# Normalised multi-head attention plus a two-of-eight routed expert feed-forward layer

A Trainium2 kernel in raw Bass, and a series of changes to it. Each change is traced through the code, then its result is given.

The kernel walks groups `G`, two per head pair. Each group computes score blocks, row maxima and exponentials, transposes the probabilities of the group before, projects the next pair, and interleaves routing and expert work. `Queues.add` collects instructions per engine, and `close` sorts the vector and scalar queues of each group by `DVE_ORDER` and `ACT_ORDER`, while the other queues keep the order of the calls. `emit` turns every entry of `needs` into a semaphore wait ahead of the instruction, unless the queue has already waited for that value. The eight PSUM banks are handed out by `take`, which picks the smallest estimated `due`; `freed` names the last reader of a bank, and the next writer waits for it.

## The inputs

The reference program's inputs, by name, type and shape:

~~~text
L0_attn_x: float32 [16, 512, 128]
L0_attn_norm_scale: float32 [128]
L0_attn_wq: float32 [128, 16, 64]
L0_attn_wk: float32 [128, 16, 64]
L0_attn_wv: float32 [128, 16, 64]
L0_attn_w_out: float32 [16, 64, 128]
L0_attn_b_out: float32 [128]
L0_ffn_rw1: float32 [128, 512]
L0_ffn_rb1: float32 [512]
L0_ffn_rw2: float32 [512, 8]
L0_ffn_rb2: float32 [8]
L0_ffn_w1: float32 [8, 128, 512]
L0_ffn_b1: float32 [8, 512]
L0_ffn_w2: float32 [8, 512, 128]
L0_ffn_b2: float32 [8, 128]
~~~

## The kernel

This version passes the check below. Parts that the changes do not touch are left out, as marked.

~~~python
from contextlib import ExitStack
import numpy as np
import concourse.bass as bass
from concourse import mybir
F32 = mybir.dt.float32
F32R = mybir.dt.float32r
I32 = mybir.dt.int32
U32 = mybir.dt.uint32
ALU = mybir.AluOpType
ACT = mybir.ActivationFunctionType
AX = mybir.AxisListType
P = 128
D = 128
S = 512
H = 16
DH = 64
HP = H // 2
QT = S // P
E = 8
HID = 512
NC = HID // P
GB = 2 * HP
BIG = 1.0e30
ROW = 132
WARM = 16
WSPLIT = 24
PE_ORDER = [
    "S0 S1 T0 T1 kq T2 T3 inverse spread ahead attend experts route weighted".split(),
    "S0 S1 T1 T0 kq T3 T2 inverse spread attend ahead experts route weighted".split(),
]
DVE_ORDER = ["max0 inverse turn0 max1 turn1 low values sums side".split()] * 2
ACT_ORDER = [
    "exp00 turn0 high exp01 turn1 exp10 exp11 values side".split(),
    "turn0 exp00 exp01 high exp10 turn1 exp11 values side".split(),
]
PLAN = {
    -5: [("rows",)],
    -3: [("turn",)],
    -2: [("in",)],
    0: [("out",), ("h", 0), ("halves", 0), ("h", 1), ("halves", 1), ("h", 2), ("halves", 2), ("h", 3)],
    3: [("y",)],
    5: [("back",), ("add", 0), ("add", 1)],
}
OWN = {0: {-1: [("turn",)]}, -1: {2: [("y",)], 3: [("back",), ("add", 0), ("add", 1)]}}
AHEAD = {
    1: [("halves", 3)],
}
HOLD = {
    "S0": (0.9, 4.0), "S1": (0.7, 6.5), "T": (0.5, 1.6), "kq": (0.8, 1.8), "V": (0.8, 2.2), "PV": (3.6, 1.7),
    "R": (0.2, 2.3), "OP": (1.7, 0.5), "h1": (0.8, 3.7), "w2": (2.9, 1.3), "xg": (0.5, 3.9), "yT": (0.6, 5.1),
    "r1": (0.8, 3.7), "hT": (0.6, 0.4), "xT": (0.5, 3.7), "oT": (0.5, 2.6), "other": (0.9, 1.3),
}
ORDERS = {"dve": DVE_ORDER, "act": ACT_ORDER}
class Queues:
    def __init__(self):
        self.items = {"pe": [], "dve": [], "act": [], "pool": [], "sp": []}
        self.open = {k: [] for k in self.items}
        self.count = {}
        self.value = {}
    def add(self, engine, make, needs=(), name=None, step=1, sem=None, place="side"):
        key = None
        if name is not None:
            key = sem or (engine + "_" + name[0])
            self.count.setdefault(key, 0)
        self.open[engine].append((place, make, [n for n in needs if n is not None], name, key, step))
    def close(self, odd=0):
        for engine, waiting in self.open.items():
            order = ORDERS[engine][odd] if engine in ORDERS else ["side"]
            for place, make, needs, name, key, step in sorted(waiting, key=lambda w: order.index(w[0])):
                if key is not None:
                    self.count[key] += step
                    self.value[name] = (key, self.count[key])
                self.items[engine].append((make, needs, key, step))
            waiting.clear()
    def emit(self, engine, eng, sems):
        seen = {}
        for make, needs, key, step in self.items[engine]:
            for sem, value in (self.value[n] for n in needs):
                if seen.get(sem, 0) < value:
                    eng.wait_ge(sems[sem], value)
                    seen[sem] = value
            ins = make(eng)
            if key is not None:
                ins.then_inc(sems[key], step)
def block_kernel(nc, x, wq, wk, wv, wout, ns, bout, rw1, rb1, rw2, rb2, w1, w2, bias, ident, tri, consts, out):
    T = x.shape[0]
    NB = T // S
    GROUPS = NB * GB
    PAIRS = NB * HP
    REGION = T + S
    NT = (2 * T) // S + E - 1
    EARLY = NB // 2
    FIRST = EARLY * GB + 10
    LAST = NB - 1
    q = Queues()
    add = q.add
    with ExitStack() as ctx:
        def sb(name, shape, dt=F32, to=ctx):
            return to.enter_context(nc.sbuf_tensor(name, shape, dt))
        xin = sb("xin", [P, 3, QT, D])
        idn = sb("idn", [P, P])
        TRI = sb("TRI", [P, P])
        ONES = sb("ONES", [P, P])
        CON = sb("CON", [P, 3, QT * E])
        TILES = sb("TILES", [P, NT])
        WQ = sb("WQ", [P, 2, H * DH], F32R)
        WK = sb("WK", [P, 2, H * DH], F32R)
        WV = sb("WV", [P, 2, H * DH], F32R)
        WO = sb("WO", [P, HP, D])
        RB2 = sb("RB2", [P, 1])
        RB1 = sb("RB1", [P, NC])
        RB1H = sb("RB1H", [P, NC])
        NS = sb("NS", [P, 1])
        BO = sb("BO", [P, 1])
        HALF = sb("HALF", [P, 2 * QT])
        bn = sb("bn", [P, QT, 6])
        mv = sb("mv", [P, NB, QT, 2])
        sqi = sb("sqi", [P, 2 * QT])
        sqo = sb("sqo", [P, NB, 2 * QT])
        HR = sb("HR", [P, QT, D])
        PAD = sb("PAD", [P, QT, ROW])
        TOK = sb("TOK", [P, NB * QT], I32)
        HT = sb("HT", [P, 2, 2, S], F32R)
        V = sb("V", [P, QT, H * DH])
        QS = sb("QS", [P, 2, 2, S], F32R)
        KS = sb("KS", [P, 2, 2, S], F32R)
        PR = sb("PR", [P, 8, S])
        PT = sb("PT", [P, 4, QT, S])
        NM = sb("NM", [P, 8])
        junk = sb("junk", [1, 4])
        RS = sb("RS", [P, 2, 2, QT])
        RI = sb("RI", [P, 2, 32])
        RT = sb("RT", [P, 2, 32])
        RB = sb("RB", [P, 2, S])
        OT = sb("OT", [P, 4, S])
        acc = sb("acc", [P, QT, D])
        LG = sb("LG", [P, QT, E])
        gt = sb("gt", [P, 8, QT, E])
        gm = sb("gm", [P, 8, QT])
        PM = sb("PM", [P, 2, QT + 1, E])
        IDX = sb("IDX", [P, 2, 2, QT], U32)
        BIN = sb("BIN", [P, E, 16])
        BT = sb("BT", [P, 2, 16])
        IDW = sb("IDW", [P, 4, QT, 2])
# ... lines 145 to 148 left out
        REG = sb("REG", [1, 2 * NT + E], I32)
        with ExitStack() as routing:
            XQ = sb("XQ", [P, 2, QT, D], F32, routing)
            XR = sb("XR", [P, 2, 2, QT, ROW], F32, routing)
            XT = sb("XT", [P, 2, S], F32R, routing)
            R1 = sb("R1", [P, 2, HID], F32R, routing)
            R2 = sb("R2", [P, NC, 32], F32, routing)
            HS = sb("HS", [P, NC, S], F32, routing)
            TH = sb("TH", [P, 2, S], F32, routing)
            LG4 = sb("LG4", [P, S], F32, routing)
            RAW = sb("RAW", [P, 2, 512], F32, routing)
            SPL = sb("SPL", [P, 2, 2, 512], F32R, routing)
        E1 = sb("E1", [P, 2, 512], F32R)
        E2 = sb("E2", [P, 2, 512], F32R)
        XG = sb("XG", [P, 2, QT, ROW])
        X2 = sb("X2", [P, 2, S], F32R)
        HH = sb("HH", [P, NC, 2, S], F32R)
        ZZ = sb("ZZ", [P, 4, S])
        ZT = sb("ZT", [P, 2, S])
        YT = sb("YT", [P, S])
        YS = sb("YS", [P, 2, QT, D])
        l_rows = nc.dram_tensor("l_rows", (2, 2 * QT, P), F32, kind="Internal").ap()
        slots = nc.dram_tensor("slots", (E * REGION + (E - 1) * S, ROW), F32, kind="Internal").ap()
        w_tab = nc.dram_tensor("w_tab", (2, E, P, 2 * 512), F32, kind="Internal").ap()
        b_tab = nc.dram_tensor("b_tab", (E, P, 16), F32, kind="Internal").ap()
        pairs = [ctx.enter_context(nc.psum_tensor(f"pair{i}", [P, 2, 512], F32)) for i in range(4)]
# ... lines 175 to 178 left out
        def take(kind, choices):
            work, hold = HOLD.get(kind, HOLD["other"])
            c = min(choices, key=lambda c: max(due[k] for k in c))
            now[0] = max(now[0], *(due[k] for k in c)) + work
            for k in c:
                due[k] = now[0] + hold
            return c[0]
        def xbank(kind):
            return take(kind, [(k,) for k in range(8)])
        def pair_of_banks(t):
            return take("S%d" % (t % 2), [(k, k + 1) for k in range(0, 8, 2)])
        xv = x.rearrange("(b t p) d -> b p t d", t=QT, p=P)
        ov = out[0:T].rearrange("(b t p) d -> b p t d", t=QT, p=P)
        def load(name, dst, src):
            add("sp", lambda e: e.dma_start(dst, src), name=("load", name), step=16, sem="load_" + name)
        def load_x(b):
            if b < NB:
                add("sp", lambda e: e.dma_start(xin[:, b % 3], xv[b]), needs=[("st", b - 3)] if b >= 3 else [],
                    name=("x", b), step=16, sem=f"x_{b % 3}")
        def load_q(r):
            if r < NB:
                add("sp", lambda e: e.dma_start(XQ[:, r % 2], xv[r]), needs=[("xc", r - 2), ("bn", r - 2)] if r >= 2 else [],
                    name=("xq", r), step=16, sem=f"xq_{r % 2}")
        wk_s = PT[:, 2, 0:2].rearrange("p a b -> p (a b)")
        wq_s = PT[:, 2, 2:4].rearrange("p a b -> p (a b)")
        wv_s = PT[:, 3, 0:2].rearrange("p a b -> p (a b)")
        r1_s = PT[:, 3, 2]
        def three(e, ps, w, m):
            e.matmul(ps, w[1], m[0], start=True, stop=False)
            e.matmul(ps, w[0], m[1], start=False, stop=False)
            return e.matmul(ps, w[0], m[0], start=False, stop=True)
        def split_weights(name, src, dst, chunks, scale=1.0, on="pool"):
            for c in chunks:
                s = slice(c * 512, (c + 1) * 512)
# ... lines 213 to 221 left out
        def stage_raw(n):
            src = (w1 if n < E else w2)[:, n % E * 512:(n % E + 1) * 512]
            add("sp", lambda e: e.dma_start(RAW[:, n % 2], src), needs=[("slo", n - 2)] if n >= 2 else [],
                name=("raw", n), step=16, sem=f"raw_{n % 2}")
        def split_raw(n):
            r = n % 2
            old = ("tab", n - 2) if n >= 2 else None
            add("act", lambda e: e.copy(SPL[:, r, 0], RAW[:, r]), needs=[("raw", n), old], name=("shi", n))
            add("pool", lambda e: e.tensor_tensor(SPL[:, r, 1], RAW[:, r], SPL[:, r, 0], ALU.subtract),
                needs=[("shi", n), old], name=("slo", n))
        def store_split(n):
            add("sp", lambda e: e.dma_start(w_tab[n // E][n % E].rearrange("p (a c) -> p a c", a=2), SPL[:, n % 2].bitcast(F32)),
                needs=[("slo", n)], name=("tab", n), step=16, sem=f"tab_{n % 2}")
# ... lines 235 to 248 left out
        def first_rows():
            for t in range(QT):
                add("dve", lambda e, t=t: e.tensor_scalar(HR[:, t], xin[:, 0, t], mv[:, 0, t, 0:1], sqo[:, 0, QT + t:QT + t + 1],
                                                          ALU.subtract, ALU.mult),
                    needs=[("mv", 0), ("x", 0), ("pow", 0)], name=("hc", 0))
        def attention_rows(b):
            mean = mv[:, b, :, 0:1].to_broadcast(full)
            rr = sqo[:, b, QT:2 * QT].unsqueeze(2).to_broadcast(full)
            add("pool", lambda e: e.tensor_tensor(HR[:], xin[:, b % 3], mean, ALU.subtract),
                needs=[("mv", b), ("x", b), ("hT", b - 1) if b else None], name=("hc", b))
            add("pool", lambda e: e.tensor_tensor(HR[:], HR[:], rr, ALU.mult), needs=[("hc", b), ("pow", b)], name=("hr", b))
        def routed_rows(r):
            mean = mv[:, r, :, 0:1].to_broadcast(full)
            rx = sqo[:, r, 0:QT].unsqueeze(2).to_broadcast(full)
            a, c = (XR[:, r % 2, k, :, 0:D] for k in range(2))
            old = [("sc", r - 2), ("xT", r - 2)] if r >= 2 else []
            add("pool", lambda e: e.tensor_tensor(c, XQ[:, r % 2], mean, ALU.subtract), needs=[("mv", r), ("xq", r), *old],
                name=("xc", r))
# ... lines 267 to 272 left out
        def turn_h(b):
            bk = xbank("hT")
            def make(e):
                for t in range(QT):
                    m = e.transpose(bank[bk][:, t * P:(t + 1) * P], HR[:, t, :], idn[:])
                return m
            add("pe", make, needs=[("hr", b) if b else ("hc", 0), ("load", "id"), freed.get(bk)], name=("hT", b))
            old = [("V", b - 2, 1, QT - 1), ("q", b * HP - HP - 1)] if b >= 2 else []
            hi, lo = HT[:, b % 2, 0, :], HT[:, b % 2, 1, :]
            add("dve", lambda e: e.tensor_scalar(hi, bank[bk], NS[:], None, ALU.mult),
                needs=[("hT", b), ("load", "ns"), *old], name=("hTs", b, 0))
            add("dve", lambda e: e.scalar_tensor_tensor(lo, bank[bk], NS[:], hi, ALU.mult, ALU.subtract),
                needs=[("hTs", b, 0)], name=("hTs", b, 1))
            freed[bk] = ("hTs", b, 1)
        def turn_x(r):
            bk = xbank("xT")
            def make(e):
                for t in range(QT):
                    m = e.transpose(bank[bk][:, t * P:(t + 1) * P], XR[:, r % 2, 0, t, 0:D], idn[:])
                return m
            add("pe", make, needs=[("xr", r, 0), ("load", "id"), freed.get(bk)], name=("xT", r))
            old = [("r1", r - 1, NC - 1)] if r else []
            add("act", lambda e: e.copy(XT[:, 0, :], bank[bk]), needs=[("xT", r), *old], name=("xTs", r, 0))
            add("dve", lambda e: e.tensor_tensor(XT[:, 1, :], bank[bk], XT[:, 0, :], ALU.subtract),
                needs=[("xTs", r, 0), *old], name=("xTs", r, 1))
            freed[bk] = ("xTs", r, 1)
        def values(b, f, t):
            bk = xbank("V")
            h = [HT[:, b % 2, k, t * P:(t + 1) * P] for k in range(2)]
            w = [WV[:, k, f * 512:(f + 1) * 512] for k in range(2)]
            add("pe", lambda e: three(e, bank[bk], h, w), needs=[("hTs", b, 1), ("wlo", "wv", f), freed.get(bk)],
                name=("V", b, f, t))
            old = [("PV", b * HP - HP + 4 * f + 3)] if b else []
            dst = V[:, t, f * 512:(f + 1) * 512]
            if t % 2:
                add("act", lambda e: e.copy(dst, bank[bk]), needs=[("V", b, f, t), *old], name=("Vs", b, f, t), place="values")
            else:
                add("dve", lambda e: e.tensor_copy(dst, bank[bk]), needs=[("V", b, f, t), *old], name=("Vs", b, f, t), place="values")
            freed[bk] = ("Vs", b, f, t)
        def tiles_of(n, key):
            A = KS if key else QS
            return A[:, n % 2, 0, :], A[:, n % 2, 1, :]
        def project(n, key):
            b, p = divmod(n, HP)
            M, name = (WK, "k") if key else (WQ, "q")
            bk = xbank("kq")
            w = [M[:, k, p * P:(p + 1) * P] for k in range(2)]
            h = [HT[:, b % 2, k, :] for k in range(2)]
            add("pe", lambda e: three(e, bank[bk], w, h), needs=[("hTs", b, 1), ("wlo", "w" + name, p // 4), freed.get(bk)],
                name=(name, n))
            hi, lo = tiles_of(n, key)
            old = [("S", n - 2, QT - 1)] if n >= 2 else []
            add("act", lambda e: e.copy(hi, bank[bk]), needs=[(name, n), *old], name=(name + "hi", n), place="high")
            add("dve", lambda e: e.tensor_tensor(lo, bank[bk], hi, ALU.subtract), needs=[(name + "hi", n), *old],
                name=(name + "lo", n), place="low")
            freed[bk] = (name + "lo", n)
        def scores(n, t):
            bk = pair_of_banks(t)
            at[t % 2] = bk
            qh, ql = tiles_of(n, False)
            kh, kl = tiles_of(n, True)
            cols = slice(t * P, (t + 1) * P)
            half = [slice(0, DH), slice(DH, P)]
            def make(e):
                for k, (a, c) in enumerate(((qh, kl), (qh, kh), (ql, kh))):
                    for j in range(2):
                        m = e.matmul(bank[bk + j], a[half[j], cols], c[half[j], :], start=(k == 0), stop=(k == 2))
                return m
            add("pe", make, needs=[("qlo", n), ("klo", n), freed.get(bk), freed.get(bk + 1)], name=("S", n, t))
        at = [0, 0]
        def maxima(n, t):
            both = pairs[at[t % 2] // 2]
            add("dve", lambda e: e.tensor_reduce(NM[:, 2 * t:2 * t + 2], both[:], AX.X, ALU.max, negate=True),
                needs=[("S", n, t), ("exp", n - 1, t, 1) if n else None], name=("max", n, t), place=f"max{t % 2}")
        def probs(n, t, j):
            k = 2 * t + j
            bk = at[t % 2] + j
            add("act", lambda e: e.activation(PR[:, k, :], bank[bk], ACT.Exp, bias=NM[:, k:k + 1],
                                              accum_out=RS[:, n % 2, j, t:t + 1]),
                needs=[("max", n, t), ("T", n - 1, t, j) if n else ("warm",), ("ri", n - 2) if n >= 2 else None],
                name=("exp", n, t, j), place=f"exp{t % 2}{j}")
            freed[bk] = ("exp", n, t, j)
        def turn_probs(n, t, j):
            k = 2 * t + j
            bk = xbank("T")
            def make(e):
                for c in range(QT):
                    m = e.transpose(bank[bk][:, c * P:(c + 1) * P], PR[:, k, c * P:(c + 1) * P], idn[:])
                return m
            add("pe", make, needs=[("exp", n, t, j), freed.get(bk)], name=("T", n, t, j))
            dst = PT[:, n % 2 * 2 + j, :, t * P:(t + 1) * P]
            src = bank[bk].rearrange("p (c q) -> p c q", c=QT)
            old = [("PV", n - 2)] if n >= 2 else []
            if n == 1:
                old = [("wlo", "wk", 0), ("wlo", "wk", 1), ("wlo", "wq", 0), ("wlo", "wq", 1), ("wlo", "wv", 1), ("wlo", "r1", 0)]
            if j:
                add("act", lambda e: e.copy(dst, src), needs=[("T", n, t, j), *old], name=("PT", n, t, j), place=f"turn{t % 2}")
            else:
                add("dve", lambda e: e.tensor_copy(dst, src), needs=[("T", n, t, j), *old], name=("PT", n, t, j), place=f"turn{t % 2}")
            freed[bk] = ("PT", n, t, j)
        def weighted(n):
            b, p = divmod(n, HP)
            bk = xbank("PV")
            def make(e):
                for k in range(QT):
                    for j in range(2):
                        h = 2 * p + j
                        m = e.matmul(bank[bk][j * DH:(j + 1) * DH, :], V[:, k, h * DH:(h + 1) * DH],
                                     PT[:, n % 2 * 2 + j, k, :], start=(k == 0), stop=(k == QT - 1))
                return m
            add("pe", make, needs=[("PT", n, QT - 1, 0), ("PT", n, QT - 1, 1), ("Vs", b, p // 4, QT - 1), ("Vs", b, p // 4, QT - 2),
                                   freed.get(bk)], name=("PV", n))
            add("dve", lambda e: e.tensor_tensor(OT[:, n % 4, :], bank[bk], RB[:, n % 2, :], ALU.mult),
                needs=[("PV", n), ("RB", n), ("OP", (n - 4) | 1) if n >= 4 else None], name=("OT", n))
            freed[bk] = ("OT", n)
        def denominators(n):
            add("dve", lambda e: e.reciprocal(RI[:, n % 2, 0:2 * QT], RS[:, n % 2].rearrange("p h t -> p (h t)")),
                needs=[("exp", n, QT - 1, 1), ("rt", n - 2) if n >= 2 else ("ri0",)], name=("ri", n), place="inverse")
            if n < PAIRS - 1:
                add("dve", lambda e: e.transpose(RT[:, n % 2], RI[:, n % 2]),
                    needs=[("ri", n), ("rrow", n - 2) if n >= 2 else None], name=("rt", n), place="inverse")
        def spread(n):
            if n == PAIRS - 1:
                bk = xbank("R")
                wide = HR[:].rearrange("p t (h d) -> p t h d", h=2)
                add("dve", lambda e: e.tensor_copy(wide, RI[:, n % 2, 0:2 * QT].rearrange("p (h t) -> p t h", h=2).unsqueeze(3)
                                                   .to_broadcast([P, QT, 2, DH])),
                    needs=[("ri", n), ("hT", LAST)], name=("rw",))
                def make(e):
                    for t in range(QT):
                        m = e.transpose(bank[bk][:, t * P:(t + 1) * P], HR[:, t, :], idn[:])
                    return m
                add("pe", make, needs=[("rw",), freed.get(bk)], name=("R", n))
                add("dve", lambda e: e.tensor_copy(RB[:, n % 2, :], bank[bk]), needs=[("R", n), ("OT", n - 2)],
                    name=("RB", n), sem="last")
# ... lines 408 to 412 left out
            add("sp", lambda e: e.dma_start(RB[:, n % 2, :], l_rows[n % 2].rearrange("(h t) q -> h (t q)", h=2).unsqueeze(1)
                                            .to_broadcast([2, DH, S])),
                needs=[("rrow", n), ("OT", n - 2) if n >= 2 else None], name=("RB", n), step=16, sem=f"RB_{n % 2}")
        def project_out(n):
            b, p = divmod(n, HP)
            bk = xbank("OP")
            add("pe", lambda e: e.matmul(bank[bk], WO[:, p - 1, :], OT[:, (n - 1) % 4, :], start=True, stop=False),
                needs=[("OT", n - 1), ("load", "wo"), freed.get(bk)], name=("OPa", n))
            add("pe", lambda e: e.matmul(bank[bk], WO[:, p, :], OT[:, n % 4, :], start=False, stop=True),
                needs=[("OT", n)], name=("OP", n))
            dst = acc[:].rearrange("p t d -> p (t d)")
            if p == 1:
                add("dve", lambda e: e.tensor_scalar(dst, bank[bk], BO[:], None, ALU.add),
                    needs=[("OP", n), ("load", "bo"), ("oT", b - 1) if b else None], name=("acc", n), place="sums")
            else:
                add("dve", lambda e: e.tensor_tensor(dst, bank[bk], dst, ALU.add), needs=[("OP", n), ("acc", n - 2)],
                    name=("acc", n), place="sums")
            freed[bk] = ("acc", n)
        def finish(b):
            bk = xbank("oT")
            def make(e):
                for t in range(QT):
                    m = e.transpose(bank[bk][:, t * P:(t + 1) * P], acc[:, t, :], idn[:])
                return m
            add("pe", make, needs=[("acc", b * HP + HP - 1), freed.get(bk)], name=("oT", b))
            rows = xin[:, b % 3].rearrange("p t d -> p (t d)")
            if EARLY <= b < LAST:
                add("dve", lambda e: e.tensor_copy(rows, bank[bk]), needs=[("oT", b), ("hc", b)], name=("sum", b))
            else:
                add("dve", lambda e: e.tensor_tensor(rows, bank[bk], rows, ALU.add),
                    needs=[("oT", b), ("x", b), ("hc", b), ("again",) if b == LAST else None], name=("sum", b))
            freed[bk] = ("sum", b)
            if b < EARLY or b == LAST:
                add("sp", lambda e: e.dma_start(ov[b], xin[:, b % 3]), needs=[("sum", b)], name=("st", b), step=16,
                    sem=f"st_{b % 3}")
# ... lines 448 to 456 left out
        def chain():
            if adds:
                return [adds[-1]]
            return [("st", b) for b in range(EARLY - 3, EARLY)] + [("base",), ("spare_out",)]
        def router(r, c):
            bk = xbank("r1")
            w = [R1[:, k, c * P:(c + 1) * P] for k in range(2)]
            m = [XT[:, k, :] for k in range(2)]
            add("pe", lambda e: three(e, bank[bk], w, m), needs=[("xTs", r, 1), ("wlo", "r1", 0), freed.get(bk)],
                name=("r1", r, c))
            add("act", lambda e: e.activation(TH[:, c % 2, :], bank[bk], ACT.Tanh, bias=RB1H[:, c:c + 1], scale=0.5),
                needs=[("r1", r, c), ("rb1h",), ("hs", r, c - 2) if c >= 2 else (("hs", r - 1, c + 2) if r else None)],
                name=("th", r, c))
            add("act", lambda e: e.activation(HS[:, c, :], bank[bk], ACT.Identity, bias=RB1[:, c:c + 1]),
                needs=[("r1", r, c), ("load", "rb1"), ("lg", r - 1) if r else None], name=("hz", r, c))
            freed[bk] = ("hz", r, c)
            add("pool", lambda e: e.tensor_tensor(TH[:, c % 2, :], TH[:, c % 2, :], HS[:, c, :], ALU.mult),
# ... lines 474 to 476 left out
        def logits(r):
            bk = xbank("lg")
            def make(e):
                for c in range(NC):
                    m = e.matmul(bank[bk][32 * c:32 * c + 32, :], R2[:, c, :], HS[:, c, :], start=True, stop=True,
                                 tile_position=(0, 32 * c))
                return m
            add("pe", make, needs=[("hs", r, NC - 1), ("load", "r2"), freed.get(bk)], name=("lg", r))
            add("dve", lambda e: e.tensor_scalar(LG4[:], bank[bk], 0.5, RB2[:], ALU.mult, ALU.add),
                needs=[("lg", r), ("load", "rb2"), ("lgT", r - 1) if r else None], name=("lgs", r))
            freed[bk] = ("lgs", r)
        iota8, iota72, regions = (CON[:, k, :] for k in range(3))
        def turn_logits(r):
            bk = xbank("lgT")
            def make(e):
                for t in range(QT):
                    m = e.transpose(bank[bk][:, t * P:(t + 1) * P], LG4[:, t * P:(t + 1) * P], idn[:])
                return m
            add("pe", make, needs=[("lgs", r), ("load", "id"), freed.get(bk)], name=("lgT", r))
            parts = bank[bk].rearrange("p (t c e) -> p t e c", t=QT, c=NC)[:, :, 0:E]
            add("dve", lambda e: e.tensor_reduce(LG[:], parts, AX.X, ALU.add),
                needs=[("lgT", r), ("gate", r - 1, 6) if r else None], name=("gate", r, 0))
            freed[bk] = ("gate", r, 0)
        def choose(r, part):
            def step(k, make, *more):
                add("dve", make, needs=[("gate", r, k - 1), *more], name=("gate", r, k))
            def flat(t):
                return t.rearrange("p t e -> p (t e)")
            def wide(t):
                return t.unsqueeze(2).to_broadcast([P, QT, E])
            def grid(t):
                return t.rearrange("p (t e) -> p t e", t=QT)
# ... lines 509 to 527 left out
            if part == 2:
# ... lines 529 to 532 left out
                add("dve", lambda e: e.tensor_copy(PM[:, 1 - r % 2, 0], PM[:, r % 2, QT]),
                    needs=[("pm", r, QT - 1), ("pos", r - 1) if r else None], name=("pm", r, QT))
        def place(r):
            bk = xbank("pos")
            mask = gt[:, 5].rearrange("p t e -> p (t e)")
            base = PM[:, r % 2, 0:QT].rearrange("p t e -> p (t e)")
            def make(e):
                e.matmul(bank[bk][:, 0:QT * E], TRI[:], mask, start=True, stop=False)
                return e.matmul(bank[bk][:, 0:QT * E], ONES[:], base, start=False, stop=True)
# ... lines 542 to 557 left out
        def scatter(r):
            for k in range(2):
                for t in range(QT):
                    add("pool", lambda e, k=k, t=t: e.indirect_dma_start(
                        slots, bass.IndirectOffsetOnAxis(ap=IDX[:, r % 2, k, t:t + 1], axis=0), XR[:, r % 2, k, t, :], None),
                        needs=[("gate", r, 24), ("tok", r), ("xr", r, 1)], name=("sc", r), step=16, sem=f"sc_{r % 2}")
# ... lines 564 to 568 left out
            def step(k, make):
                add("dve", make, needs=[*last], name=("tot", k))
                last[0] = ("tot", k)
# ... lines 572 to 592 left out
        def pads(ex):
            def make(e):
                r = e.value_load(REG[:, 2 * NT + ex:2 * NT + ex + 1], min_val=0, max_val=E * REGION - S)
                return e.dma_start(slots[bass.ds(r, S)].rearrange("(t p) d -> p t d", p=P), PAD[:])
            add("sp", make, needs=[("tot", 13), ("pad",), ("sc", LAST), ("sc", LAST - 1)], name=("pads", ex), step=16, sem="pads")
        def fetch_rows(i):
            def rows(e):
                row = e.value_load(REG[:, NT + i:NT + i + 1], min_val=0, max_val=E * REGION + (E - 2) * S)
                return e.dma_start(XG[:, i % 2], slots[bass.ds(row, S)].rearrange("(t p) d -> p t d", p=P))
            add("sp", rows, needs=[("pads", E - 1), ("xg", i - 2) if i >= 2 else None, ("idw", i - 2) if i >= 2 else None],
                name=("rows", i), step=16, sem=f"rows_{i % 2}")
# ... lines 604 to 606 left out
            def weights(e):
                ex = e.value_load(REG[:, i:i + 1], min_val=0, max_val=E - 1)
                return e.dma_start(dst[:].rearrange("p a c -> p (a c)").bitcast(F32),
                                   w_tab[k][bass.ds(ex, 1)].rearrange("a p c -> p (a c)"))
# ... lines 611 to 613 left out
                def offsets(e):
                    ex = e.value_load(REG[:, i:i + 1], min_val=0, max_val=E - 1)
                    return e.dma_start(BT[:, i % 2], b_tab[bass.ds(ex, 1)].rearrange("a p c -> p (a c)"))
# ... lines 617 to 620 left out
            def make(e):
                for t in range(QT):
                    m = e.transpose(bank[bk][:, t * P:(t + 1) * P], XG[:, i % 2, t, 0:D], idn[:])
                return m
# ... lines 625 to 632 left out
        def expert_in(i, c):
            bk = xbank("h1")
            n = i * NC + c
            w = [E1[:, k, c * P:(c + 1) * P] for k in range(2)]
            m = [X2[:, k] for k in range(2)]
            add("pe", lambda e: three(e, bank[bk], w, m), needs=[("xl", i), ("w", i, 0), freed.get(bk)], name=("h1", i, c))
            add("act", lambda e: e.activation(ZT[:, n % 2], bank[bk], ACT.Tanh, bias=BT[:, i % 2, 8 + c:9 + c], scale=0.5),
                needs=[("h1", i, c), ("bt", i), ("s", n - 2) if n >= 2 else None], name=("zt", n))
            add("act", lambda e: e.activation(ZZ[:, n % 4], bank[bk], ACT.Identity, bias=BT[:, i % 2, c:c + 1]),
                needs=[("h1", i, c), ("bt", i), ("lo", n - 4) if n >= 4 else None], name=("zz", n))
            freed[bk] = ("zz", n)
        def expert_halves(i, c):
            n = i * NC + c
            r = n % 4
            hi, lo = HH[:, c, 0], HH[:, c, 1]
            old = ("w2", i - 1) if i else None
            add("dve", lambda e: e.scalar_tensor_tensor(ZZ[:, r], ZT[:, n % 2], 1.0, ZZ[:, r], ALU.add, ALU.mult),
                needs=[("zt", n), ("zz", n)], name=("s", n))
            add("dve", lambda e: e.tensor_copy(hi, ZZ[:, r]), needs=[("s", n), old], name=("hi", n))
            add("pool", lambda e: e.tensor_tensor(lo, ZZ[:, r], hi, ALU.subtract), needs=[("hi", n), old], name=("lo", n))
        def expert_out(i):
            bk = xbank("w2")
            def make(e):
                for c in range(NC):
                    wh, wl = (E2[:, k, c * P:(c + 1) * P] for k in range(2))
                    e.matmul(bank[bk], wh, HH[:, c, 0], start=(c == 0), stop=False)
                    e.matmul(bank[bk], wl, HH[:, c, 0], start=False, stop=False)
                    m = e.matmul(bank[bk], wh, HH[:, c, 1], start=False, stop=(c == NC - 1))
                return m
# ... lines 662 to 665 left out
        def give_back(i):
            bk = xbank("yT")
            def make(e):
                for t in range(QT):
                    m = e.transpose(bank[bk][:, t * P:(t + 1) * P], YT[:, t * P:(t + 1) * P], idn[:])
                return m
            add("pe", make, needs=[("ye", i), freed.get(bk)], name=("yT", i))
            add("dve", lambda e: e.tensor_tensor(YS[:, i % 2], bank[bk].rearrange("p (t d) -> p t d", t=QT),
                                                 IDW[:, i % 4, :, 1:2].to_broadcast(full), ALU.mult),
                needs=[("yT", i), ("idw", i), ("sadd", i - 2, 2) if i >= 2 else None], name=("ys", i))
            freed[bk] = ("ys", i)
        def add_rows(i, ts):
            old = [] if adds and adds[-1][:2] == ("sadd", i) else chain()
            for t in ts:
                add("pool", lambda e, t=t: e.indirect_dma_start(
                    out, bass.IndirectOffsetOnAxis(ap=IDW[:, i % 4, t, 0:1].bitcast(U32), axis=0), YS[:, i % 2, t, :], None,
                    compute_op=ALU.add),
                    needs=[("ys", i), *old], name=("sadd", i, ts[0]), step=16, sem="sadd")
            adds.append(("sadd", i, ts[0]))
# ... lines 685 to 757 left out
        def splitting(G):
            n, ph = divmod(G - WSPLIT, 2)
            if ph == 0 and 0 <= n < 2 * E:
                stage_raw(n)
            if ph == 0 and 0 <= n - 1 < 2 * E:
                split_raw(n - 1)
            if ph == 1 and 0 <= n - 1 < 2 * E:
                store_split(n - 1)
        def attending(G):
            b, g = divmod(G, GB)
            if g == 0 and b == 0:
                for t in range(QT):
                    values(0, 0, t)
            if g == 0 and 0 < b < NB:
                values(b, 0, 2)
                values(b, 0, 3)
            if b < NB and g in (4, 8):
                values(b, 1, g // 2 - 2)
                values(b, 1, g // 2 - 1)
            if b + 1 < NB and g == 12:
                values(b + 1, 0, 0)
                values(b + 1, 0, 1)
# ... lines 780 to 782 left out
            if g == 5 and b:
                finish(b - 1)
            if b + 1 < NB and g == 9:
                turn_h(b + 1)
            if b + 1 < NB and g == 5:
                attention_rows(b + 1)
            if g == 12 and b:
                load_x(b + 2)
        def route(G):
            r, h = divmod(G, 8)
            if 0 < r <= NB:
                if h == 0:
                    choose(r - 1, 1)
                    choose(r - 1, 2)
                if h == 1:
                    place(r - 1)
                if h == 2:
                    scatter(r - 1)
            if r >= NB:
                return
            if h in (0, 2):
# ... lines 804 to 810 left out
            if h == 7:
                choose(r, 0)
            if r + 1 < NB:
                if h == 3:
                    stats(r + 1)
# ... lines 816 to 819 left out
        def counting(G):
            k = G - 8 * NB
            if k == 2:
                totals()
# ... lines 824 to 833 left out
        def step(i, what, c=0):
            if what == "rows" and i >= 2:
                fetch_rows(i)
            if what == "in" and i:
                fetch_weights(i, 0)
            if what == "out" and i:
                fetch_weights(i, 1)
            if what == "turn":
                turn_rows(i)
            if what == "h":
                expert_in(i, c)
            if what == "halves":
                expert_halves(i, c)
            if what == "y":
                expert_out(i)
            if what == "back":
                give_back(i)
            if what == "add":
                add_rows(i, (2 * c, 2 * c + 1))
        def steps(G, plan):
            for i in range((G - FIRST) // 3 + 3, (G - FIRST) // 3 - 4, -1):
                if 0 <= i < NT:
                    d = G - FIRST - 3 * i
                    own = OWN.get(i - NT if i else 0)
                    for what in plan.get(d, ()):
                        if not own or all(what not in w for w in own.values()):
                            step(i, *what)
                    for what in own.get(d, ()) if own and plan is PLAN else ():
                        step(i, *what)
        def experts(G):
            steps(G, PLAN)
        def halves_after(G):
            steps(G, AHEAD)
        def again(G):
            if G == GROUPS + 2:
                add("sp", lambda e: e.dma_start(xin[:, LAST % 3], ov[LAST]), needs=[adds[-1], ("hc", LAST)], name=("again",),
                    step=16, sem="again")
        def group(G):
            n, odd = divmod(G, 2)
            live = G < GROUPS
            m = (G - 1) // 2
            old = [(m, 2 * ((G - 1) % 2) + t, j) for t in range(2) for j in range(2)] if 1 <= G <= GROUPS else []
            even = G % 2 == 0 and 1 <= G <= GROUPS
            def score(t):
                if live:
                    scores(n, 2 * odd + t)
                    maxima(n, 2 * odd + t)
                    for j in range(2):
                        probs(n, 2 * odd + t, j)
            for part in PE_ORDER[odd]:
                if part in ("S0", "S1"):
                    score(int(part[1]))
                elif part in ("T0", "T1", "T2", "T3"):
                    if old:
                        turn_probs(*old[int(part[1])])
                elif part == "kq":
                    if live and n + 1 < PAIRS:
                        project(n + 1, odd == 0)
                elif part == "inverse":
                    if even:
                        denominators(G // 2 - 1)
                elif part == "ahead":
                    halves_after(G)
                elif part == "attend":
                    attending(G)
                elif part == "spread":
                    if even:
                        spread(G // 2 - 1)
                elif part == "route":
                    route(G)
                elif part == "experts":
                    starting(G)
                    splitting(G)
                    counting(G)
                    experts(G)
                    again(G)
                elif part == "weighted":
                    if odd and 0 <= G - 3 < GROUPS:
                        weighted((G - 3) // 2)
            q.close(odd)
        q.close()
        for G in range(GROUPS + 6):
            group(G)
        sems = {k: ctx.enter_context(nc.semaphore("s_" + k)) for k in q.count}
        block = ctx.enter_context(nc.Block())
        @block.sync
        def _(eng):
            q.emit("sp", eng, sems)
            for k, v in q.count.items():
                if k.startswith(("st_", "sadd", "spare_out", "base", "rrow", "tab", "b_tab", "sc_", "pads")):
                    eng.wait_ge(sems[k], v)
        @block.tensor
        def _(eng):
            q.emit("pe", eng, sems)
        @block.vector
        def _(eng):
            q.emit("dve", eng, sems)
        @block.scalar
        def _(eng):
            q.emit("act", eng, sems)
        @block.gpsimd
        def _(eng):
            q.emit("pool", eng, sems)
def arrange(a):
    f = np.ascontiguousarray
    x = a["L0_attn_x"]
    T = x.shape[0] * x.shape[1]
    nt = (2 * T) // S + E - 1
    lane = np.tile(np.arange(E, dtype=np.float32), QT)
# ... lines 943 to 945 left out
    return {
        "x": f(x.reshape(-1, D)),
        "wq": f(a["L0_attn_wq"].reshape(D, H * DH)),
        "wk": f(a["L0_attn_wk"].reshape(D, H * DH)),
        "wv": f(a["L0_attn_wv"].reshape(D, H * DH)),
        "wout": f(a["L0_attn_w_out"].reshape(HP, P, D).transpose(1, 0, 2).reshape(P, HP * D)),
        "ns": f(a["L0_attn_norm_scale"].reshape(D, 1)),
# ... lines 953 to 957 left out
        "w1": f(a["L0_ffn_w1"].transpose(1, 0, 2).reshape(D, E * HID)),
        "w2": f(a["L0_ffn_w2"].reshape(E, NC, P, D).transpose(2, 0, 1, 3).reshape(P, E * NC * D)),
        "bias": f(np.concatenate([b1, b2, np.zeros((E, P, 3), np.float32)], 2)),
        "ident": np.eye(P, dtype=np.float32),
        "tri": np.triu(np.ones((P, P), np.float32), 1),
        "consts": f(np.tile(consts, (P, 1))),
    }
def kernel(**inputs):
    import concourse.bacc as _bacc
    from concourse.bass_utils import run_bass_kernel_spmd as _run
    shape = inputs["L0_attn_x"].shape
    arrays = arrange({k: np.asarray(v) for k, v in inputs.items()})
    nc = _bacc.Bacc("TRN2", target_bir_lowering=False, num_devices=1)
    args = [nc.dram_tensor(f"in_{n}", v.shape, F32, kind="ExternalInput").ap() for n, v in arrays.items()]
    args.append(nc.dram_tensor("out_0", (shape[0] * shape[1] + S, D), F32, kind="ExternalOutput").ap())
    block_kernel(nc, *args)
    r = _run(nc, [{f"in_{n}": v for n, v in arrays.items()}], core_ids=[0])
    return np.asarray(r.results[0]["out_0"])[:shape[0] * shape[1]].reshape(shape)
~~~

## The check

Each version is built for the chip and then run in the instruction-level simulator with its race detector on. The run must end, and the outputs must be finite and agree with the reference within bounds. A version can fail by a data race (a PSUM bank conflict among them), a semaphore race, a deadlock, NaN or inf, wrong values, a read of memory that it has not written, or a refusal by the build. The simulator fills memory that was never written with NaN and refuses most reads of bytes that still belong to an earlier tile.

## Change 1, to the kernel above

This one passes the check and is taken as given; some later changes start from it.

~~~diff
--- before.py
+++ after.py
@@ -25,8 +25,8 @@
 WARM = 16
 WSPLIT = 24
 PE_ORDER = [
-    "S0 S1 T0 T1 kq T2 T3 inverse spread ahead attend experts route weighted".split(),
-    "S0 S1 T1 T0 kq T3 T2 inverse spread attend ahead experts route weighted".split(),
+    "S0 S1 T0 T1 kq inverse spread ahead attend experts route weighted".split(),
+    "S0 S1 T0 T1 kq inverse spread attend ahead experts route weighted".split(),
 ]
 DVE_ORDER = ["max0 inverse turn0 max1 turn1 low values sums side".split()] * 2
 ACT_ORDER = [
@@ -349,27 +349,29 @@
             bk = at[t % 2] + j
             add("act", lambda e: e.activation(PR[:, k, :], bank[bk], ACT.Exp, bias=NM[:, k:k + 1],
                                               accum_out=RS[:, n % 2, j, t:t + 1]),
-                needs=[("max", n, t), ("T", n - 1, t, j) if n else ("warm",), ("ri", n - 2) if n >= 2 else None],
+                needs=[("max", n, t), ("T", n - 1, t) if n else ("warm",), ("ri", n - 2) if n >= 2 else None],
                 name=("exp", n, t, j), place=f"exp{t % 2}{j}")
             freed[bk] = ("exp", n, t, j)
-        def turn_probs(n, t, j):
-            k = 2 * t + j
-            bk = xbank("T")
-            def make(e):
-                for c in range(QT):
-                    m = e.transpose(bank[bk][:, c * P:(c + 1) * P], PR[:, k, c * P:(c + 1) * P], idn[:])
-                return m
-            add("pe", make, needs=[("exp", n, t, j), freed.get(bk)], name=("T", n, t, j))
-            dst = PT[:, n % 2 * 2 + j, :, t * P:(t + 1) * P]
-            src = bank[bk].rearrange("p (c q) -> p c q", c=QT)
+        def turn_probs(n, t):
+            two = [xbank("T"), xbank("T")]
+            def make(e):
+                for j in range(2):
+                    for c in range(QT):
+                        for r in range(2):
+                            rows = slice(r * DH, r * DH + DH)
+                            at = (j * QT + c) * DH
+                            m = e.transpose(bank[two[r]][:, at:at + DH], PR[rows, 2 * t + j, c * P:(c + 1) * P], idn[rows, rows])
+                return m
+            add("pe", make, needs=[("exp", n, t, 0), ("exp", n, t, 1), freed.get(two[0]), freed.get(two[1])], name=("T", n, t))
             old = [("PV", n - 2)] if n >= 2 else []
             if n == 1:
                 old = [("wlo", "wk", 0), ("wlo", "wk", 1), ("wlo", "wq", 0), ("wlo", "wq", 1), ("wlo", "wv", 1), ("wlo", "r1", 0)]
-            if j:
-                add("act", lambda e: e.copy(dst, src), needs=[("T", n, t, j), *old], name=("PT", n, t, j), place=f"turn{t % 2}")
-            else:
-                add("dve", lambda e: e.tensor_copy(dst, src), needs=[("T", n, t, j), *old], name=("PT", n, t, j), place=f"turn{t % 2}")
-            freed[bk] = ("PT", n, t, j)
+            dst = [PT[:, n % 2 * 2:n % 2 * 2 + 2, :, t * P + r * DH:t * P + r * DH + DH] for r in range(2)]
+            src = [bank[two[r]].rearrange("p (j c q) -> p j c q", j=2, c=QT) for r in range(2)]
+            add("dve", lambda e: e.tensor_copy(dst[0], src[0]), needs=[("T", n, t), *old], name=("PT", n, t, 0), place=f"turn{t % 2}")
+            add("act", lambda e: e.copy(dst[1], src[1]), needs=[("T", n, t), *old], name=("PT", n, t, 1), place=f"turn{t % 2}")
+            for r in range(2):
+                freed[two[r]] = ("PT", n, t, r)
         def weighted(n):
             b, p = divmod(n, HP)
             bk = xbank("PV")
@@ -872,7 +874,7 @@
             n, odd = divmod(G, 2)
             live = G < GROUPS
             m = (G - 1) // 2
-            old = [(m, 2 * ((G - 1) % 2) + t, j) for t in range(2) for j in range(2)] if 1 <= G <= GROUPS else []
+            old = [(m, 2 * ((G - 1) % 2) + t) for t in range(2)] if 1 <= G <= GROUPS else []
             even = G % 2 == 0 and 1 <= G <= GROUPS
             def score(t):
                 if live:
@@ -883,7 +885,7 @@
             for part in PE_ORDER[odd]:
                 if part in ("S0", "S1"):
                     score(int(part[1]))
-                elif part in ("T0", "T1", "T2", "T3"):
+                elif part in ("T0", "T1"):
                     if old:
                         turn_probs(*old[int(part[1])])
                 elif part == "kq":
~~~

## Change 2, on top of change 1

~~~diff
--- before.py
+++ after.py
@@ -25,8 +25,8 @@
 WARM = 16
 WSPLIT = 24
 PE_ORDER = [
-    "S0 S1 T0 T1 kq inverse spread ahead attend experts route weighted".split(),
-    "S0 S1 T0 T1 kq inverse spread attend ahead experts route weighted".split(),
+    "S0 S1 T0 kq T1 inverse spread ahead attend experts route weighted".split(),
+    "S0 S1 T0 kq T1 inverse spread attend ahead experts route weighted".split(),
 ]
 DVE_ORDER = ["max0 inverse turn0 max1 turn1 low values sums side".split()] * 2
 ACT_ORDER = [
~~~

In both lists of `PE_ORDER`, the projection `kq` moves from after `T1` to between `T0` and `T1`. Two things are to be checked: whether every bank handed to `T1` is freed by an instruction that `DVE_ORDER` and `ACT_ORDER` do not place behind `turn1`, and whether the bank handed to `kq` is freed by one that does not sit behind `high` or `low`.

Count time from the end of `S1`'s `take`. `T0`'s two calls add 0.5 each and hold 1.6, so its banks are due at 2.1 and 2.6 if neither call waits for an older bank. `S0`'s pair is due by 4.0 − 0.7 = 3.3, and `S1`'s pair at 6.5. `kq` adds 0.8 and holds 1.8, so its bank is due no earlier than 1.8 + 1.8 = 3.6. That bank is freed by `low`, which `DVE_ORDER` puts behind `turn1`, but `S0`'s two banks are both due before it, so `T1`'s two calls never reach it or `S1`'s pair, and the second does not repeat the first's bank, due at 3.9 or later. What they can get is safe: `turn0`, `exp00` and `exp01` all stand ahead of `turn1`, and the `high` in front of `exp01` in even groups waits for a `kq` that PE issues before `T1`.

`kq` chooses when `T1` has taken nothing, so no `turn1` copy of this group can free its bank. `T0`'s first bank, at 2.1, is due before the score banks; waits for older banks can delay it in odd groups, but there `exp00` and `exp01` stand ahead of `high`, and before an even group `weighted` has moved `now` by 3.6, except before group 2, where no older bank delays it. It is freed by a `turn0` copy, ahead of `high` in both scalar lists and ahead of `low`; older banks are freed by earlier groups.

Verdict: it passes the check.

Result: the version passed the check.

## Change 3, to the kernel above

~~~diff
--- before.py
+++ after.py
@@ -45,11 +45,7 @@
 AHEAD = {
     1: [("halves", 3)],
 }
-HOLD = {
-    "S0": (0.9, 4.0), "S1": (0.7, 6.5), "T": (0.5, 1.6), "kq": (0.8, 1.8), "V": (0.8, 2.2), "PV": (3.6, 1.7),
-    "R": (0.2, 2.3), "OP": (1.7, 0.5), "h1": (0.8, 3.7), "w2": (2.9, 1.3), "xg": (0.5, 3.9), "yT": (0.6, 5.1),
-    "r1": (0.8, 3.7), "hT": (0.6, 0.4), "xT": (0.5, 3.7), "oT": (0.5, 2.6), "other": (0.9, 1.3),
-}
+HOLD = {"S0": (0.9, 4.0), "S1": (0.7, 5.3), "T": (0.5, 1.9), "kq": (0.8, 1.8), "V": (0.8, 1.6), "PV": (3.6, 1.1), "R": (0.2, 1.1), "OP": (1.7, 1.1), "h1": (0.8, 3.1), "w2": (2.9, 1.0), "xg": (0.5, 3.9), "yT": (0.6, 3.9), "r1": (0.8, 2.8), "hT": (0.6, 2.8), "xT": (0.5, 3.4), "oT": (0.5, 1.7), "other": (0.9, 1.2)}
 ORDERS = {"dve": DVE_ORDER, "act": ACT_ORDER}
 class Queues:
     def __init__(self):
@@ -89,8 +85,10 @@
     PAIRS = NB * HP
     REGION = T + S
     NT = (2 * T) // S + E - 1
-    EARLY = NB // 2
-    FIRST = EARLY * GB + 10
+    ROUTE = 5
+    STEP = 4
+    EARLY = ROUTE * NB // GB
+    FIRST = ROUTE * NB + 10
     LAST = NB - 1
     q = Queues()
     add = q.add
~~~

The bank timing estimates in `HOLD` change, and `EARLY` and `FIRST` are computed from a new `ROUTE` of 5, with `STEP` also defined. Two things are to be checked: whether `fetch_rows` still enters the `sp` queue behind the `pads` transfers it waits for, given the schedules in `route` and `counting`, and whether every `st` name that `chain` lists is a store issued by `finish`.

`steps` works at `d = G - FIRST - 3 * i`, now with `FIRST` equal to 5·NB + 10. `fetch_rows(2)` enters `sp` in group 5·NB + 11 and needs `("pads", E - 1)`. `pads` needs `("tot", 13)`, and `counting` calls `totals()` at `k == 2`, which is group 8·NB + 2. The wait is far too early, yet PE stalls two groups before it: by `OWN[0]`, `turn_rows(0)` is queued in group 5·NB + 9 and transposes `XG` rows that `fetch_rows(0)` loads only after the same `pads`.

`chain` lists `st` from `EARLY - 3` to `EARLY - 1`, and `finish` stores every `b < EARLY`, so with `EARLY` at least 3 those names exist.

The circle closes as follows. PE stands at `turn_rows(0)` with the next group's `S0` behind it. The vector queue waits for PE, directly or through the scalar queue: it cannot pass the `max0` that needs that `S0`, and the next `inverse`, with its `("rt", n)`, lies behind. `sp` waits for that `rt` before it can move the pair's row into `RB`. `pads` need the vector engine at `("tot", 13)`, about 3·NB groups further. No queue moves.

Verdict: it deadlocks.

Result: the version deadlocked.

~~~text
DeadlockException: Deadlock detected!
simulate(): machine quiescent with 15 timeline(s) still parked — deadlock:
  Core 0: SP waits for DVE, DVE waits for ACT, ACT waits for PE, PE waits for SP.
  Core 0: SP is stuck at I-581 (EventSemaphore, just before kernel.py:409): s_dve_rt (Sem172) is 44 and must be >= 45. DVE I-20810 (StreamTranspose, kernel.py:390) would add 1, but comes 20 instructions af
~~~

## Change 4, on top of change 1

~~~diff
--- before.py
+++ after.py
@@ -366,12 +366,15 @@
             old = [("PV", n - 2)] if n >= 2 else []
             if n == 1:
                 old = [("wlo", "wk", 0), ("wlo", "wk", 1), ("wlo", "wq", 0), ("wlo", "wq", 1), ("wlo", "wv", 1), ("wlo", "r1", 0)]
-            dst = [PT[:, n % 2 * 2:n % 2 * 2 + 2, :, t * P + r * DH:t * P + r * DH + DH] for r in range(2)]
-            src = [bank[two[r]].rearrange("p (j c q) -> p j c q", j=2, c=QT) for r in range(2)]
-            add("dve", lambda e: e.tensor_copy(dst[0], src[0]), needs=[("T", n, t), *old], name=("PT", n, t, 0), place=f"turn{t % 2}")
-            add("act", lambda e: e.copy(dst[1], src[1]), needs=[("T", n, t), *old], name=("PT", n, t, 1), place=f"turn{t % 2}")
-            for r in range(2):
-                freed[two[r]] = ("PT", n, t, r)
+            for j in range(2):
+                dst = PT[:, n % 2 * 2 + j, :, t * P:(t + 1) * P]
+                src = bank[two[j]].rearrange("p (c q) -> p c q", c=QT)
+                if j:
+                    add("act", lambda e: e.copy(dst, src), needs=[("T", n, t), *old], name=("PT", n, t, 1), place=f"turn{t % 2}")
+                else:
+                    add("dve", lambda e, dst=dst, src=src: e.tensor_copy(dst, src), needs=[("T", n, t), *old], name=("PT", n, t, 0),
+                        place=f"turn{t % 2}")
+                freed[two[j]] = ("PT", n, t, j)
         def weighted(n):
             b, p = divmod(n, HP)
             bk = xbank("PV")
~~~

The copies out of `turn_probs` now take one bank per head, reading `bank[two[j]]` as four blocks of 128 columns, while the transposes in `make` stay as they were. Two things are to be checked: whether the scalar-engine lambda sees the `dst` and `src` of `j` equal to 1, and whether the columns `make` writes in each bank are those the copy into `PT` expects there.

The loop runs `j` as 0, then 1, and only the second pass reaches the `act` branch. `emit` calls that lambda after the loop, when `dst` and `src` still hold head 1's slice of `PT` and `two[1]`. The vector lambda binds head 0's as defaults. This place holds.

`make` still chooses the bank by row half: `bank[two[r]][:, at:at + DH]` with `at = (j * QT + c) * DH`. So `two[0]` holds queries 0–63 of both heads, in eight pieces of 64 columns: head 0's key chunks 0 to 3, then head 1's. The copy reads `two[0]` as head 0 in four blocks of 128. Its block 0 puts chunk 1 of queries 0–63 where chunk 0 of queries 64–127 belongs, and blocks 2 and 3 carry head 1's probabilities. Only piece 0 of `two[0]` and piece 7 of `two[1]` land correctly.

All 512 columns are written and both copies wait for `("T", n, t)`, so nothing races or is unwritten. `weighted` multiplies `V` by probabilities of other chunks, queries and heads, and the output is wrong.

Verdict: it gives wrong values.

Result: the version gave wrong values.

~~~text
output 0 (16, 512, 128): relative error 1.485e-01 (under 2e-2 is asked for); farthest at (12, 405, 44): 1.3001890182495117 for 0.11545572429895401
~~~
